# A change to a kernel

A Trainium2 kernel in raw Bass. Each change is traced through the code before it is run; then its result is given, and at the end why.

## The inputs

From the reference program:

~~~python
kernel_name = 'mk_adaln_attn_ffn_d1_seqx_r8_65ba74'
~~~

The reference program's inputs, by name, type and shape:

~~~text
x: float32 [4, 256, 256]
fside_BxSxS_0: float32 [4, 256, 256]
cond_512: float32 [4, 64]
L0_cond_w: float32 [256]
L0_cond_u: float32 [256]
L0_attn_Wq: float32 [256, 2048]
L0_attn_Wk: float32 [256, 512]
L0_attn_Wv: float32 [256, 512]
L0_attn_Wg: float32 [2048, 4]
L0_attn_Wd: float32 [512, 4]
L0_attn_Wo: float32 [2048, 256]
L0_cond2_w: float32 [256]
L0_cond2_u: float32 [256]
L0_ffn_gate_weight: float32 [64, 256]
L0_ffn_gate_up_weights: float32 [64, 256, 192]
L0_ffn_down_weights: float32 [64, 96, 256]
~~~

## The kernel

This version passes the check below. Parts that the changes do not touch are left out, as marked.

~~~python
from contextlib import ExitStack
import numpy as np
import concourse.bass as bass
from concourse import mybir
ALU = mybir.AluOpType
ACT = mybir.ActivationFunctionType
AX = mybir.AxisListType
F32 = mybir.dt.float32
F32R = mybir.dt.float32r
P = 128
KIB = 1024
BIG = float(2.0 ** 100)
# ... lines 13 to 17 left out
def adaln_attn_ffn(nc, x, side, cond, w1, u1, Wq, Wk, Wv, Wg, Wd, Wo, w2, u2, gate_w, gate_up, down, out):
    NB, T, C = x.shape
# ... lines 20 to 22 left out
    NTB = NT // P
    KV = Wg.shape[1]
    HD = P
    H = Wq.shape[1] // HD
    G = H // KV
    NE, _, I2 = gate_up.shape
    I = I2 // 2
    TD = cond.shape[1]
    TOPK = 8
    SCALE = float(HD) ** -0.5
    NU = NB * KV
# ... lines 34 to 40 left out
    empty_d = nc.dram_tensor("empty_rows", [NB, KV, T], F32, kind="Internal").ap()
    comb_d = nc.dram_tensor("combine_rows", [NE, NT], F32, kind="Internal").ap()
    with ExitStack() as ctx:
# ... lines 44 to 48 left out
        def sem(name):
            return ctx.enter_context(nc.semaphore(name))
# ... lines 51 to 73 left out
        wu = tiny("wu", [P, 8])
# ... lines 75 to 89 left out
        ekv = at("ekv", [P, CC, T], take(2 * KIB))
# ... lines 91 to 94 left out
        nb_ = at("nbk", [P, CC, T + 8], take(CC * (T + 8) * 4))
# ... lines 96 to 100 left out
        wqh = at("wqh", [P, CC, H * HD], take(16 * KIB), F32R)
        wql = at("wql", [P, CC, H * HD], take(16 * KIB), F32R)
# ... lines 103 to 128 left out
        wq_raw = at("wq_raw", [P, CC, H * HD], r1)
        pth = [at(f"pth{i}", [P, BANK], r1 + 4 * KIB * i, F32R) for i in range(3)]
        ptl = [at(f"ptl{i}", [P, BANK], r1 + 4 * KIB * i + 2 * KIB, F32R) for i in range(3)]
        emp = [at(f"emp{i}", [P, KV, P], r1 + 12 * KIB + 2 * KIB * i, F32R) for i in range(2)]
        side_tm = at("side_tm", [P, NTB, C], r3)
        x_tm = at("x_tm", [P, NTB, C], r3 + 8 * KIB)
# ... lines 135 to 137 left out
        gw_rows = at("gw_rows", [NE, C], row_off)
# ... lines 139 to 142 left out
        cond_b = at("cond_b", [P, NB * TD], k0)
# ... lines 144 to 172 left out
        combT = at("combT", [NE, NT], take(4 * KIB))
        rmx = at("rmx", [P, NTB], take(32))
        rtop = at("rtop", [P, NTB, TOPK], take(256))
        rs8 = at("rs8", [P, NTB], take(32))
# ... lines 177 to 184 stand in the diff
        turned_act = sem("turned_act")
        tf_sum = sem("tf_sum")
        tf_ready = sem("tf_ready")
        dec_ready = sem("dec_ready")
        wkv_hi, wkv_lo = sem("wkv_hi"), sem("wkv_lo")
        wq_hi, wq_lo = sem("wq_hi"), sem("wq_lo")
        dve_seq = sem("dve_seq")
        act_seq = sem("act_seq")
        cond_in = sem("cond_in")
        cond_exp = sem("cond_exp")
        cond_uv = sem("cond_uv")
        cond_scan = sem("cond_scan")
        cond_sum = sem("cond_sum")
        h_full, h_hi, h_lo = sem("h_full"), sem("h_hi"), sem("h_lo")
        proj_done, proj_hi, proj_lo = sem("proj_done"), sem("proj_hi"), sem("proj_lo")
        gate_exp = sem("gate_exp")
        bias_ready = sem("bias_ready")
# ... lines 202 to 207 stand in the diff
        ot_done, ot_copied = sem("ot_done"), sem("ot_copied")
        out_done, x_added = sem("out_done"), sem("x_added")
        gu_loaded = [sem("gu_loaded0"), sem("gu_loaded1")]
        w_hi, w_lo = sem("w_hi"), sem("w_lo")
        sig2_ready, h2_full, h2_hi, h2_lo = sem("sig2_ready"), sem("h2_full"), sem("h2_hi"), sem("h2_lo")
        rt_logits, rt_shift, rt_exp, rt_comb, rt_turned, rt_copied, rt_stored = (
            sem(n) for n in ("rt_logits", "rt_shift", "rt_exp", "rt_comb", "rt_turned", "rt_copied", "rt_stored"))
        wb_loaded = [sem(f"wb_loaded{j}") for j in range(FK)]
        u_ready = sem("u_ready")
        gu_done, silu_done, a_ready, a_hi, a_lo, dn_done = (
            sem(n) for n in ("gu_done", "silu_done", "a_ready", "a_hi", "a_lo", "dn_done"))
        y_ready, y_turned, y_copied, stored = (sem(n) for n in ("y_ready", "y_turned", "y_copied", "stored"))
        def round_projs(u):
            b, n = divmod(u, KV)
            r = [("Q", u + 2, i) for i in range(2)] if u + 2 < NU else []
# ... lines 223 to 229 stand in the diff
        order = {}
        for j in first_projs + [j for u in range(NU) for j in round_projs(u)]:
# ... lines 232 to 255 stand in the diff
            d = sum(s[0] in by_dve for s in startup[:k])
            return d, k - d
        block = ctx.enter_context(nc.Block())
# ... lines 259 to 279 stand in the diff
                sp.dma_start(bias_d[b].rearrange("n (t p) -> (n t) p", p=P), brow[:]).then_inc(rows_stored, 16)
                sp.wait_ge(empty_ready, b + 1)
                sp.dma_start(empty_d[b].rearrange("n (t p) -> (n t) p", p=P), erow[:]).then_inc(rows_stored, 16)
                sp.wait_ge(rows_stored, 32 * (b + 1))
                if b >= 2:
                    sp.wait_ge(logits, 3 * KV * (b - 1))
# ... lines 286 to 296 stand in the diff
            def load_wb(g, first=False):
                for j in range(FK):
                    if not first:
                        sp.wait_ge(a_ready, g * STEPS - STEPS + 2 * j + 2)
                    e0, r0 = divmod(j * P, I)
                    n0 = I - r0
                    for e, p0, p1 in ((e0, 0, n0), (e0 + 1, n0, P)):
                        sp.dma_start(wb[j][p0:p1, :], comb_d[bass.ds(g * EG + e, 1), :].to_broadcast([p1 - p0, NT])).then_inc(wb_loaded[j], 16)
# ... lines 305 to 319 left out
            for i in range(4):
                sp.wait_ge(y_copied, i + 1)
                sp.dma_start(tm(out, 0)[:, 0:2, :] if i == 0 else out.rearrange("b (j p) c -> p (b j) c", p=P)[:, 2 * i:2 * i + 2, :],
# ... lines 323 to 325 left out
        def _(pool):
# ... lines 327 to 330 left out
            def f32(a):
                return a.bitcast(F32)
            def cond_products(job):
                n = job_no[job]
                b = job[1]
                pool.wait_ge(cond_exp, n + 1)
                nc.gpsimd.tensor_tensor(eukv[:], euk[:], vT[:, :, b * T:(b + 1) * T], ALU.mult).then_inc(cond_uv, 1)
            def cond_sums(job):
                n = job_no[job]
                pool.wait_ge(cond_scan, n + 1)
                pool.wait_ge(cond_uv, n + 1)
# ... lines 342 to 348 stand in the diff
            def normalise(u):
                pool.wait_ge(recips, u + 1)
                for lg, c in ((lg0, 0), (lg1, 1)):
                    t = lg[u % 2]
# ... lines 353 to 379 stand in the diff
                for j in range(CC):
                    pool.wait_ge(w_hi, g * 3 + (j + 1))
                    src = gu_raw[par][:, :, j, :].rearrange("p e (s i) -> p s e i", s=2)
                    hi = f32(guh[par][:, j]).rearrange("p s (e i) -> p s e i", e=EG)
                    lo = gul[par][:, j].rearrange("p s (e i) -> p s e i", e=EG)
                    for s in range(2):
                        ins = nc.gpsimd.tensor_tensor(lo[:, s], src[:, s], hi[:, s], ALU.subtract)
                    ins.then_inc(w_lo, 1)
                pool.wait_ge(w_hi, g * 3 + 3)
                nc.gpsimd.tensor_tensor(dnl[par][:], dn_raw[par][:], f32(dnh[par][:]), ALU.subtract).then_inc(w_lo, 1)
# ... lines 390 to 395 left out
        def _(act):
# ... lines 397 to 403 left out
            copy = lambda o_, i_, s=1.0: nc.scalar.activation(o_, i_, ACT.Copy, scale=s)
            def empty_startup(k):
                what, a, c = startup[k]
                act.wait_ge(turned, k + 1)
                p = bank_of(k)
                if what == "x":
                    s_ = slice(a * BANK, (a + 1) * BANK)
                    act.wait_ge(turned, k + 1)
                    copy(xT[:, c, s_], p)
                    return nc.scalar.activation(sig[:, c, s_], p, ACT.Sigmoid)
                if what == "gw":
                    return copy(gwT[:], p[:, 0:CC * NE].rearrange("p (c e) -> p c e", c=CC))
                if what == "wq":
                    return copy(wT[:, 2 * a:2 * a + 2, :], p.rearrange("p (m c) -> p m c", m=2))
                if what == "wv":
                    return copy(wvT[:, 2 * a:2 * a + 2, :], p.rearrange("p (m c) -> p m c", m=2))
                return copy(wgd[:], p[:, 0:CC * 2 * KV].rearrange("p (c e) -> p c e", c=CC))
            def proj_hi_part(j):
                kind, i, h = j
                k = order[j]
                act.wait_ge(proj_done, k + 1)
                p = ps[:, k % 2, :]
                if kind == "Q":
                    if i == 0 and h == 0:
                        act.wait_ge(wkv_lo, 2)
                    copy(qh[:, 2 * h:2 * h + 2, :], p.rearrange("p (m t) -> p m t", m=2), -SCALE).then_inc(proj_hi, 1)
                elif kind == "K":
                    if i == 1 and h == 0:
                        act.wait_ge(turned, len(startup))
                    copy(kh[i % 2][:, 2 * h:2 * h + 2, :], p.rearrange("p (m t) -> p m t", m=2)).then_inc(proj_hi, 1)
                elif kind == "V":
                    copy(vh[i % 2][:, h, :], p).then_inc(proj_hi, 1)
                elif kind == "G":
                    copy(gd[:], p[:, 0:TB * 2 * KV].rearrange("p (t e) -> p t e", t=TB)).then_inc(proj_hi, 1)
                    act.wait_ge(proj_lo, k + 1)
                    nc.scalar.activation(gs[:], ge[:], ACT.Exp).then_inc(gate_exp, 1)
                else:
                    if i > 0:
                        act.wait_ge(rows_stored, 32 * i)
                    copy(brow[:], p[0:8, 0:P]).then_inc(proj_hi, 1)
            def cond_exps(job):
                act.wait_ge(cond_in, job_no[job] + 1)
                nc.scalar.activation(ek[:], ek[:], ACT.Exp)
                nc.scalar.activation(euk[:], euk[:], ACT.Exp).then_inc(cond_exp, 1)
            def h_hi_part(b):
                act.wait_ge(h_full, b + 1)
                copy(hh[:, b % 2], hf[:, b % 2]).then_inc(h_hi, 1)
            def softmax_exp(u):
                for i in range(3):
                    act.wait_ge(logits, 3 * u + i + 1)
                    heads = range(G) if i == 0 else range(2 * (i - 1), 2 * i)
                    for h in heads:
                        t = (lg0 if i == 0 else lg1)[u % 2][:, h, :]
                        c = h if i == 0 else G + h
# ... lines 458 to 511 stand in the diff
                if j < CC:
                    src = gu_raw[par][:, :, j, :].rearrange("p e (s i) -> p s e i", s=2)
                    dst = guh[par][:, j].rearrange("p s (e i) -> p s e i", e=EG)
                    for s in range(2):
                        ins = copy(dst[:, s], src[:, s])
                    ins.then_inc(w_hi, 1)
                else:
                    copy(dnh[par][:], dn_raw[par][:]).then_inc(w_hi, 1)
            for j in range(3):
                split_hi(0, 0, j)
            act.wait_ge(x_added, NU)
            for hf_ in range(2):
                s_ = slice(hf_ * HALF, (hf_ + 1) * HALF)
                nc.scalar.activation(sig2[:, :, s_], xT[:, :, s_], ACT.Sigmoid).then_inc(sig2_ready, 1)
            for hf_ in range(2):
                s_ = slice(hf_ * HALF, (hf_ + 1) * HALF)
                act.wait_ge(h2_full, hf_ + 1)
                copy(h2h[:, :, s_], h2f[:, :, s_]).then_inc(h2_hi, 1)
            act.wait_ge(rt_shift, 1)
            nc.scalar.activation(rex[:], rl[:], ACT.Exp).then_inc(rt_exp, 1)
            for i in range(2):
                act.wait_ge(rt_turned, i + 1)
                copy(combT[:, i * BANK:(i + 1) * BANK], ps[0:NE, 1 + i, :]).then_inc(rt_copied, 1)
            def ffn_pair(pp, first=False, last=False):
                for s in range(2 * STEPS):
# ... lines 537 to 547 left out
                    copy(ah[s % 2][:], aact[s % 2][:]).then_inc(a_hi, 1)
# ... lines 549 to 552 left out
            for i in range(4):
                act.wait_ge(y_turned, i + 1)
                copy(osb[:, 2 * i:2 * i + 2, :], ps[:, 4 + i, :].rearrange("p (t c) -> p t c", t=2)).then_inc(y_copied, 1)
        @block.vector
        def _(dve):
# ... lines 558 to 564 left out
            def empty_startup(k):
                what, a, c = startup[k]
                dve.wait_ge(turned, k + 1)
                if what == "side":
                    return V.tensor_copy(vT[:, c, a * BANK:(a + 1) * BANK], ps[:, k % 8, :])
                return V.tensor_copy(wu[:], ps[:, k % 8, 0:8])
            def cond_part(c, b, part):
                n = job_no[(c, b)]
                v = vT[:, :, b * T:(b + 1) * T]
                d = lambda cc: decay[:, c, cc, b:b + 1]
                if part == 0:
                    V.tensor_scalar(ek[:], v, EXP_CAP, None, ALU.min)
                    for cc in range(CC):
                        ucol = wu[:, 4 * c + 2 + cc:4 * c + 3 + cc]
                        ins = V.tensor_scalar(euk[:, cc, :], v[:, cc, :], ucol, EXP_CAP, ALU.add, ALU.min)
                    ins.then_inc(cond_in, 1)
                elif part == 1:
                    dve.wait_ge(cond_exp, n + 1)
                    link(V.tensor_tensor(ekv[:], ek[:], v, ALU.mult))
                    for cc in range(CC):
                        dd = d(cc).to_broadcast([P, T])
                        V.tensor_tensor_scan(out=nf[:, cc, :], data0=dd, data1=ekv[:, cc, :], initial=0.0, op0=ALU.mult, op1=ALU.add)
                        ins = V.tensor_tensor_scan(out=df[:, cc, :], data0=dd, data1=ek[:, cc, :], initial=0.0, op0=ALU.mult, op1=ALU.add)
                    link(ins)
# ... lines 589 to 605 stand in the diff
                        V.tensor_tensor(hf[:, b % 2], nf[:], sig[:, :, b * T:(b + 1) * T], ALU.mult).then_inc(h_full, 1)
                    else:
                        link(V.scalar_tensor_tensor(out=sig[:, :, b * T:(b + 1) * T], in0=nf[:], scalar=ofac[:, b:b + 1], in1=df[:], op0=ALU.mult, op1=ALU.mult))
            def rev(a):
                return a[:, ::-1]
            def h_lo_part(b):
                dve.wait_ge(h_hi, b + 1)
                V.tensor_tensor(hl[:, b % 2], hf[:, b % 2], f32(hh[:, b % 2]), ALU.subtract).then_inc(h_lo, 1)
            def proj_lo_part(j):
                kind, i, h = j
                k = order[j]
                dve.wait_ge(proj_hi, k + 1)
                p = ps[:, k % 2, :]
                if kind == "Q":
                    s_ = slice(2 * h, 2 * h + 2)
                    V.scalar_tensor_tensor(out=ql[:, s_, :], in0=p.rearrange("p (m t) -> p m t", m=2), scalar=-SCALE,
                                           in1=f32(qh[:, s_, :]), op0=ALU.mult, op1=ALU.subtract).then_inc(proj_lo, 1)
                elif kind == "K":
                    s_ = slice(2 * h, 2 * h + 2)
                    V.tensor_tensor(kl[i % 2][:, s_, :], p.rearrange("p (m t) -> p m t", m=2), f32(kh[i % 2][:, s_, :]),
                                    ALU.subtract).then_inc(proj_lo, 1)
                elif kind == "V":
                    V.tensor_tensor(vl[i % 2][:, h, :], p, f32(vh[i % 2][:, h, :]), ALU.subtract).then_inc(proj_lo, 1)
                elif kind == "G":
                    V.tensor_scalar(ge[:], gd[:, :, 0:KV], -1.0, SIG_CAP, ALU.mult, ALU.min).then_inc(proj_lo, 1)
                    dve.wait_ge(gate_exp, i + 1)
                    link(V.tensor_scalar(gs[:], gs[:], 1.0, None, ALU.add))
                    link(V.reciprocal(gs[:], gs[:]))
                    link(V.scalar_tensor_tensor(out=gs[:], in0=gs[:], scalar=FLT_MIN, in1=gs[:], op0=ALU.is_ge, op1=ALU.mult))
                    link(V.tensor_tensor(gb[:], gs[:], gd[:, :, KV:2 * KV], ALU.mult))
                    link(V.scalar_tensor_tensor(out=gs[:], in0=gb[:], scalar=FLT_MIN, in1=gb[:], op0=ALU.is_ge, op1=ALU.mult))
                    link(V.tensor_scalar(gb[:], gs[:], FLT_MIN, -BIG, ALU.is_ge, ALU.mult))
                    V.scalar_tensor_tensor(out=bneg[:].rearrange("p n t -> p t n"), in0=gb[:], scalar=BIG, in1=gs[:],
                                           op0=ALU.add, op1=ALU.subtract).then_inc(bias_ready, 1)
                else:
                    V.tensor_tensor_scan(out=bscan[:], data0=brow[:], data1=brow[:], initial=FLT_BIG, op0=ALU.min,
                                         op1=ALU.min).then_inc(proj_lo, 1)
                    dve.wait_ge(proj_lo, k + 1)
                    if i > 0:
                        dve.wait_ge(rows_stored, 32 * i)
                    V.tensor_scalar(erow[:], bscan[:], BIG / 2, 1.0 / T, ALU.is_ge, ALU.mult).then_inc(empty_ready, 1)
            def make_logits(u):
# ... lines 648 to 651 left out
                for i in range(3):
                    dve.wait_ge(scores, 3 * u + i + 1)
                    heads = range(G) if i == 0 else range(2 * (i - 1), 2 * i)
                    for h in heads:
                        if i == 0:
                            s, t, m, c = ps[:, 2, h * P:(h + 1) * P], lg0[u % 2][:, h, :], bm0[b % 2][:, n, :], h
                        else:
                            s, t, m, c = ps[:, 2 + i, (h % 2) * T:(h % 2 + 1) * T], lg1[u % 2][:, h, :], bm1[b % 2][:, n, :], G + h
                        ins = V.tensor_tensor_reduce(t, s, m, 1.0, FLT_BIG, ALU.add, ALU.min, mneg[:, u % 2, c:c + 1])
                    ins.then_inc(logits, 1)
            def row_sums(u):
                dve.wait_ge(exps, 3 * u + 3)
                link(V.scalar_tensor_tensor(out=rsum[:, u % 2, 0:G], in0=mneg[:, u % 2, 0:G], scalar=float(T - P) / BIG,
                                            in1=rsum[:, u % 2, 0:G], op0=ALU.mult, op1=ALU.add))
# ... lines 666 to 679 stand in the diff
            V.tensor_scalar(ofac[:], tf[:], 0.2, 0.8, ALU.mult, ALU.add)
            for c in range(2):
# ... lines 682 to 726 stand in the diff
                dve.wait_ge(sig2_ready, hf_ + 1)
                V.tensor_tensor(h2f[:, :, s_], sig2[:, :, s_], sig[:, :, s_], ALU.mult).then_inc(h2_full, 1)
            for hf_ in range(2):
                s_ = slice(hf_ * HALF, (hf_ + 1) * HALF)
                dve.wait_ge(h2_hi, hf_ + 1)
                V.tensor_tensor(h2l[:, :, s_], h2f[:, :, s_], f32(h2h[:, :, s_]), ALU.subtract).then_inc(h2_lo, 1)
# ... lines 733 to 735 left out
            V.tensor_tensor(rl[:], lgt, rmx[:].unsqueeze(2).to_broadcast([P, NTB, NE]), ALU.subtract).then_inc(rt_shift, 1)
# ... lines 737 to 743 left out
            link(V.tensor_tensor(rsel[:], rex[:], rrep[:], ALU.subtract))
            link(V.tensor_reduce(rs8[:], rsel[:], AX.X, ALU.add))
            link(V.reciprocal(ri8[:], rs8[:]))
            V.tensor_tensor(rcomb[:], rsel[:], ri8[:].unsqueeze(2).to_broadcast([P, NTB, NE]), ALU.mult).then_inc(rt_comb, 1)
            def ffn_pair(pp, first=False, last=False):
                for s in range(2 * STEPS):
# ... lines 750 to 754 left out
                    V.tensor_tensor(uact[s % 2][:], ps[:, 6 + s % 2, :], wb[j][:, half * HALF:(half + 1) * HALF], ALU.mult).then_inc(u_ready, 1)
                    dve.wait_ge(u_ready, q + 1)
                    dve.wait_ge(silu_done, q + 1)
                    V.tensor_tensor(aact[s % 2][:], sact[s % 2][:], uact[s % 2][:], ALU.mult).then_inc(a_ready, 1)
                    dve.wait_ge(a_hi, q + 1)
                    V.tensor_tensor(al[s % 2][:], aact[s % 2][:], f32(ah[s % 2][:]), ALU.subtract).then_inc(a_lo, 1)
# ... lines 761 to 765 left out
            for hf_ in range(2):
                for m in range(CC):
                    xs = xT[:, m, hf_ * HALF:(hf_ + 1) * HALF]
                    V.tensor_tensor(xs, ps[:, 2 * m + hf_, :], xs, ALU.add).then_inc(y_ready, 1)
        @block.tensor
        def _(pe):
# ... lines 772 to 777 left out
            for k, (what, a, c) in enumerate(startup):
                p = ps[:, k % 8, :]
                if k >= 8:
                    d_, a_ = emptied_before(k - 7)
                    pe.wait_ge(turned_dve, d_)
# ... lines 783 to 789 stand in the diff
                elif what == "wu":
                    pe.wait_ge(ld_wu, 64)
                    ins = T_(p[:, 0:8], wu_rows[:], 8)
                elif what == "gw":
                    pe.wait_ge(ld_gw, 16)
                    for i in range(CC):
                        ins = T_(p[:, i * NE:(i + 1) * NE], gw_rows[:, i * P:(i + 1) * P], NE)
                elif what in ("wq", "wv"):
                    pe.wait_ge(ld_wq if what == "wq" else ld_wkv, 16 if what == "wq" else 32)
                    raw, n = (wq_raw, H) if what == "wq" else (wv_raw, KV)
                    for m in range(2):
                        for cc in range(CC):
                            cols = raw[:, cc, :].rearrange("p (r m) -> p m r", m=n)[:, 2 * a + m, :]
                            ins = T_(p[:, (m * CC + cc) * P:(m * CC + cc + 1) * P], cols)
                else:
                    pe.wait_ge(ld_wg, 32)
                    pe.wait_ge(turned_act, sum(s[0] not in by_dve for s in startup) - 1)
                    for cc in range(CC):
                        for m in range(H):
                            nc.tensor.matmul(p[:, cc * 2 * KV:cc * 2 * KV + KV], wT[:, m, cc * P:(cc + 1) * P], wg_sb[:, m, :],
                                             start=(m == 0), stop=(m == H - 1))
                        for m in range(KV):
                            ins = nc.tensor.matmul(p[:, cc * 2 * KV + KV:(cc + 1) * 2 * KV], wvT[:, m, cc * P:(cc + 1) * P], wd_sb[:, m, :],
                                                   start=(m == 0), stop=(m == KV - 1))
                ins.then_inc(turned, 1)
            def proj(j):
                kind, i, h = j
# ... lines 817 to 819 left out
                if k == 0:
                    pe.wait_ge(turned_act, sum(s[0] not in by_dve for s in startup))
                    pe.wait_ge(turned_dve, 5)
                if k >= 2:
                    pe.wait_ge(proj_lo, k - 1)
                if kind == "G":
                    pe.wait_ge(h_full, b + 1)
                    for t in range(TB):
                        for cc in range(CC):
                            ins = nc.tensor.matmul(p[:, t * 2 * KV:(t + 1) * 2 * KV], hf[:, b % 2, cc, t * P:(t + 1) * P], wgd[:, cc, :],
                                                   start=(cc == 0), stop=(cc == CC - 1))
                elif kind == "B":
                    pe.wait_ge(bias_ready, b + 1)
                    ins = T_(p[0:8, 0:P], bneg[:].rearrange("p n t -> p (n t)"))
                elif kind == "V":
                    if i == 0:
                        pe.wait_ge(wkv_lo, 2)
                    pe.wait_ge(h_lo, b + 1)
                    for cc in range(CC):
                        s_ = slice(h * P, (h + 1) * P)
                        ins = mm3(p, (hh[:, b % 2, cc, s_], hl[:, b % 2, cc, s_]), (wvh[:, cc, :], wvl[:, cc, :]), cc == 0, cc == CC - 1)
# ... lines 841 to 848 stand in the diff
                            s_ = slice(head * HD, (head + 1) * HD)
                            ins = mm3(p[:, m * T:(m + 1) * T], (wh[:, cc, s_], wl[:, cc, s_]), (hh[:, b % 2, cc, :], hl[:, b % 2, cc, :]),
                                      cc == 0, cc == CC - 1)
                ins.then_inc(proj_done, 1)
            def make_scores(u):
                b, n = divmod(u, KV)
                pe.wait_ge(proj_lo, order[("Q", u, 1)] + 1)
                for i in range(3):
                    if u:
                        pe.wait_ge(logits, 3 * (u - 1) + i + 1)
                    heads = range(G) if i == 0 else range(2 * (i - 1), 2 * i)
                    for h in heads:
                        if i == 0:
                            o_, qs, kk = ps[:, 2, h * P:(h + 1) * P], slice(0, P), P
                        else:
                            o_, qs, kk = ps[:, 2 + i, (h % 2) * T:(h % 2 + 1) * T], slice(P, T), T
                        ins = mm3(o_, (qh[:, h, qs], ql[:, h, qs]), (kh[b % 2][:, n, 0:kk], kl[b % 2][:, n, 0:kk]), True, True)
                    ins.then_inc(scores, 1)
            def turn_probs(u):
                for i in range(3):
# ... lines 869 to 871 left out
                    for h in range(G):
                        src = lg0[u % 2][:, h, :] if i == 0 else lg1[u % 2][:, h, (i - 1) * P:i * P]
                        ins = T_(ps[:, 5 + i, h * P:(h + 1) * P], src)
                    ins.then_inc(pt_done, 1)
            def weigh_values(u):
                b, n = divmod(u, KV)
# ... lines 878 to 884 stand in the diff
                p3 = p.rearrange("p (g q) -> p g q", g=G)
                nc.tensor.matmul(p3, val(1)[0], e_, start=False, stop=False)
                nc.tensor.matmul(p3, val(1)[1], e_, start=False, stop=True).then_inc(ot_done, 1)
# ... lines 888 to 890 left out
            def project_out(u):
                b, n = divmod(u, KV)
                pe.wait_ge(ot_copied, 2 * u + 2)
                if u == 0:
                    pe.wait_ge(ld_wo, 16)
                for m in range(CC):
                    for h in range(G):
                        ins = nc.tensor.matmul(ps[:, 7, m * T:(m + 1) * T], wo_sb[:, n * G + h, m * P:(m + 1) * P], oT[:, h, :],
                                               start=(h == 0), stop=(h == G - 1))
                ins.then_inc(out_done, 1)
            for j in first_projs[:8]:
                proj(j)
            make_scores(0)
            for j in first_projs[8:]:
                proj(j)
            make_scores(1)
# ... lines 907 to 916 stand in the diff
                project_out(u)
            pe.wait_ge(h2_full, 2)
            for t in range(NTB):
                for cc in range(CC):
                    ins = nc.tensor.matmul(ps[:, 0, t * NE:(t + 1) * NE], h2f[:, cc, t * P:(t + 1) * P], gwT[:, cc, :],
                                           start=(cc == 0), stop=(cc == CC - 1))
            ins.then_inc(rt_logits, 1)
            pe.wait_ge(h2_lo, 2)
            def gate_up_step(pp, s, first=False):
# ... lines 926 to 931 left out
                for x_ in range(2):
                    for cc in range(CC):
                        ts = slice(half * HALF, (half + 1) * HALF)
                        fs = slice(j * P, (j + 1) * P)
                        ins = mm3(ps[:, 4 + 2 * x_ + s % 2, :], (guh[g][:, cc, x_, fs], gul[g][:, cc, x_, fs]),
                                  (h2h[:, cc, ts], h2l[:, cc, ts]), cc == 0, cc == CC - 1)
# ... lines 938 to 1005 left out
~~~

## The check

Each version is built for the chip and then run in the instruction-level simulator with its race detector on. The run must end, and the outputs must be finite and agree with the reference within bounds. A version can fail by a data race, a semaphore race, a deadlock, NaN or inf, wrong values, a read of memory that it has not written, or a refusal by the build. The simulator fills memory that was never written with NaN and refuses most reads of bytes that still belong to an earlier tile. The race detector takes semaphore waits and drains, with what follows from them, as order. Queue order serves between TensorE's matmuls and transposes, except in the row-tile case below; on another engine it does not order a compute instruction's write after an earlier compute instruction's read, whatever the distance. It also counts as data races, when nothing orders them, two engines on one PSUM bank and 32-partition quadrant, reads included; two matmuls from different row tiles of one tiling mode into one bank and quadrant; and two Pool instructions in which different Q7 cores both read or both write the same 16 partitions, the cores being counted from each operand's start partition. A wait on an engine's compute instruction covers its earlier compute instructions. Most reads of SBUF or PSUM bytes last written under another tensor's name are refused, padding included.

## Change 1, to the kernel above

~~~diff
--- before.py
+++ after.py
@@ -177,8 +177,9 @@
         ri8 = at("ri8", [P, NTB], take(32))
         osb = at("osb", [P, NTB, C], take(8 * KIB))
         assert o <= 206 * KIB, o / KIB
-        ld_side, ld_x, ld_cond, ld_wu, ld_gw, ld_wg, ld_wq, ld_wkv, ld_wo = (
-            sem(n) for n in ("ld_side", "ld_x", "ld_cond", "ld_wu", "ld_gw", "ld_wg", "ld_wq", "ld_wkv", "ld_wo"))
+        ld_side, ld_x = [sem("ld_side0"), sem("ld_side1")], [sem("ld_x0"), sem("ld_x1")]
+        ld_cond, ld_wu, ld_gw, ld_wg, ld_wq, ld_wkv, ld_wo = (
+            sem(n) for n in ("ld_cond", "ld_wu", "ld_gw", "ld_wg", "ld_wq", "ld_wkv", "ld_wo"))
         ident_ready = sem("ident_ready")
         turned = sem("turned")
         turned_dve = sem("turned_dve")
@@ -202,6 +203,7 @@
         empty_ready = sem("empty_ready")
         rows_stored = sem("rows_stored")
         bm_loaded = [sem("bm_loaded0"), sem("bm_loaded1")]
+        em_loaded = [sem("em_loaded0"), sem("em_loaded1")]
         bm_ready = sem("bm_ready")
         scores, logits, exps, recips, norms = (sem(n) for n in ("scores", "logits", "exps", "recips", "norms"))
         pt_done, pt_hi, pt_lo = sem("pt_done"), sem("pt_hi"), sem("pt_lo")
@@ -223,7 +225,7 @@
             if b + 1 < NB and n == 0:
                 r += [("G", b + 1, 0), ("K", b + 1, 0), ("K", b + 1, 1)]
             if b + 1 < NB and n == 1:
-                r += [("V", b + 1, 0), ("V", b + 1, 1), ("B", b + 1, 0)]
+                r += [("B", b + 1, 0), ("V", b + 1, 0), ("V", b + 1, 1)]
             return r
         first_projs = [("G", 0, 0), ("K", 0, 0), ("K", 0, 1), ("V", 0, 0), ("V", 0, 1), ("B", 0, 0),
                        ("Q", 0, 0), ("Q", 0, 1), ("Q", 1, 0), ("Q", 1, 1)]
@@ -232,24 +234,12 @@
             order[j] = len(order)
         jobs = [(0, 0), (0, 1), (0, 2), (0, 3), (1, 0), (1, 1), (1, 2), (1, 3)]
         job_no = {j: i for i, j in enumerate(jobs)}
+        PARTS = 5
+        round_jobs = [(c, b, part) for c, b in jobs[2:] for part in range(PARTS)]
         def round_parts(u):
-            if u < 4:
-                return [(0, 2, u)]
-            if u < 8:
-                return [(0, 3, u - 4), (1, 0, u - 4)]
-            k = (u - 8) * 2 if u < 12 else 8 + (u - 12)
-            return [(1, 1 + q // 4, q % 4) for q in ([k, k + 1] if u < 12 else [k])]
-        def round_parts(u):
-            if u < 4:
-                return [(0, 2, u)]
-            if u < 6:
-                return [(0, 3, 2 * (u - 4)), (0, 3, 2 * (u - 4) + 1)]
-            k = [0, 2, 4, 6, 8, 10, 11, 12, 13, 15][u - 6:]
-            q0 = k[0]
-            q1 = k[1] if len(k) > 1 else 16
-            return [(1, q // 4, q % 4) for q in range(q0, q1)]
-        startup = ([("side", 0, 0), ("side", 0, 1), ("wu", 0, 0), ("x", 0, 0), ("x", 0, 1),
-                    ("side", 1, 0), ("side", 1, 1), ("x", 1, 0), ("x", 1, 1), ("gw", 0, 0)]
+            return round_jobs[2 * u:2 * u + 1], round_jobs[2 * u + 1:2 * u + 2]
+        startup = ([("side", 0, 0), ("side", 0, 1), ("x", 0, 0), ("x", 0, 1), ("side", 1, 0), ("side", 1, 1),
+                    ("wu", 0, 0), ("x", 1, 0), ("x", 1, 1), ("gw", 0, 0)]
                    + [("wq", m, 0) for m in range(H // 2)] + [("wv", m, 0) for m in range(KV // 2)] + [("wgd", 0, 0)])
         by_dve = ("side", "wu")
         def emptied_before(k):
@@ -259,21 +249,19 @@
         @block.sync
         def _(sp):
             tm = lambda a, q: a.rearrange("b (j p) c -> p (b j) c", p=P)[:, 4 * q:4 * q + 4, :]
-            sp.dma_start(side_tm[:, 0:4, :], tm(side, 0)).then_inc(ld_side, 16)
+            sp.dma_start(side_tm[:, 0:4, :], tm(side, 0)).then_inc(ld_side[0], 16)
+            sp.dma_start(x_tm[:, 0:4, :], tm(x, 0)).then_inc(ld_x[0], 16)
+            sp.dma_start(cond_b[:], cond.rearrange("(o b) d -> o (b d)", o=1).to_broadcast([P, NB * TD])).then_inc(ld_cond, 16)
             for i, v in enumerate((w1, u1, w2, u2)):
                 sp.dma_start(wu_rows[2 * i:2 * i + 2, :], v.rearrange("(a p) -> a p", p=P)).then_inc(ld_wu, 16)
-            sp.dma_start(cond_b[:], cond.rearrange("(o b) d -> o (b d)", o=1).to_broadcast([P, NB * TD])).then_inc(ld_cond, 16)
-            sp.dma_start(x_tm[:, 0:4, :], tm(x, 0)).then_inc(ld_x, 16)
+            sp.dma_start(side_tm[:, 4:8, :], tm(side, 1)).then_inc(ld_side[1], 16)
+            sp.dma_start(x_tm[:, 4:8, :], tm(x, 1)).then_inc(ld_x[1], 16)
             sp.dma_start(wk_raw[:], Wk.rearrange("(a p) n -> p a n", p=P)).then_inc(ld_wkv, 16)
             sp.dma_start(wv_raw[:], Wv.rearrange("(a p) n -> p a n", p=P)).then_inc(ld_wkv, 16)
             sp.dma_start(wq_raw[:], Wq.rearrange("(a p) n -> p a n", p=P)).then_inc(ld_wq, 16)
-            sp.wait_ge(ld_side, 16)
-            sp.dma_start(side_tm[:, 4:8, :], tm(side, 1)).then_inc(ld_side, 16)
-            sp.wait_ge(ld_x, 16)
-            sp.dma_start(x_tm[:, 4:8, :], tm(x, 1)).then_inc(ld_x, 16)
+            sp.dma_start(gw_rows[:], gate_w).then_inc(ld_gw, 16)
             sp.dma_start(wg_sb[:], Wg.rearrange("(p m) n -> p m n", p=P)).then_inc(ld_wg, 16)
             sp.dma_start(wd_sb[:], Wd.rearrange("(p m) n -> p m n", p=P)).then_inc(ld_wg, 16)
-            sp.dma_start(gw_rows[:], gate_w).then_inc(ld_gw, 16)
             sp.dma_start(wo_sb[:], Wo.rearrange("(m p) n -> p m n", p=P)).then_inc(ld_wo, 16)
             for b in range(NB):
                 sp.wait_ge(proj_hi, order[("B", b, 0)] + 1)
@@ -286,11 +274,12 @@
                     sp.wait_ge(ot_done, 2 * KV * (b - 1))
                 else:
                     sp.wait_ge(turned, len(startup))
-                    sp.wait_ge(wq_lo, 1)
                 row = lambda d, n: d[b:b + 1, :, 0:n].to_broadcast([P, KV, n])
                 sp.dma_start(bm1[b % 2][:], row(bias_d, T)).then_inc(bm_loaded[b % 2], 16)
                 sp.dma_start(bm0[b % 2][:], row(bias_d, P)).then_inc(bm_loaded[b % 2], 16)
-                sp.dma_start(emp[b % 2][:].bitcast(F32), row(empty_d, P)).then_inc(bm_loaded[b % 2], 16)
+                if b < 2:
+                    sp.wait_ge(wq_lo, KV)
+                sp.dma_start(emp[b % 2][:].bitcast(F32), row(empty_d, P)).then_inc(em_loaded[b % 2], 16)
             def load_raw(g, par):
                 sp.dma_start(gu_raw[par][:], gate_up[bass.ds(g * EG, EG)].rearrange("e (a p) n -> p e a n", p=P)).then_inc(gu_loaded[par], 16)
                 sp.dma_start(dn_raw[par][:], down.rearrange("e i c -> (e i) c")[bass.ds(g * (EG * I), EG * I), :].rearrange("(f p) c -> p f c", p=P)).then_inc(gu_loaded[par], 16)
@@ -342,7 +331,7 @@
                 nc.gpsimd.tensor_tensor(nf[:], nf[:], eukv[:], ALU.add).then_inc(cond_sum, 1)
                 nc.gpsimd.tensor_tensor(df[:], df[:], euk[:], ALU.add).then_inc(cond_sum, 1)
             def masks(b):
-                pool.wait_ge(bm_loaded[b % 2], 48 * (b // 2 + 1))
+                pool.wait_ge(bm_loaded[b % 2], 32 * (b // 2 + 1))
                 for m in (bm0[b % 2][:], bm1[b % 2][:, :, P:T]):
                     nc.gpsimd.affine_select(out=m, in_=m, compare_op=ALU.is_ge, fill=BIG, base=0,
                                             pattern=[[0, KV], [-1, P]], channel_multiplier=1).then_inc(bm_ready, 1)
@@ -353,27 +342,34 @@
                     w = t.shape[2]
                     nc.gpsimd.tensor_tensor(t[:], t[:], rinv[:, u % 2, c * G:c * G + G].unsqueeze(2).to_broadcast([P, G, w]),
                                             ALU.mult).then_inc(norms, 1)
+            def wq_low(n):
+                pool.wait_ge(wq_hi, n + 1)
+                w = slice(n * G * HD, (n + 1) * G * HD)
+                nc.gpsimd.tensor_tensor(wql[:, :, w], wq_raw[:, :, w], f32(wqh[:, :, w]), ALU.subtract).then_inc(wq_lo, 1)
+            cond_products((0, 0))
             pool.wait_ge(wkv_hi, 1)
             nc.gpsimd.tensor_tensor(wkl[:], wk_raw[:], f32(wkh[:]), ALU.subtract).then_inc(wkv_lo, 1)
+            cond_sums((0, 0))
             pool.wait_ge(wkv_hi, 2)
             nc.gpsimd.tensor_tensor(wvl[:], wv_raw[:], f32(wvh[:]), ALU.subtract).then_inc(wkv_lo, 1)
-            cond_products((0, 0))
-            cond_sums((0, 0))
-            pool.wait_ge(wq_hi, 1)
-            nc.gpsimd.tensor_tensor(wql[:], wq_raw[:], f32(wqh[:]), ALU.subtract).then_inc(wq_lo, 1)
+            wq_low(0)
+            wq_low(1)
+            cond_products((0, 1))
             masks(0)
-            cond_products((0, 1))
             cond_sums((0, 1))
+            wq_low(2)
+            wq_low(3)
             normalise(0)
             for u in range(NU):
                 b, n = divmod(u, KV)
                 if u + 1 < NU:
                     normalise(u + 1)
-                for c, jb, part in round_parts(u):
-                    if part == 0:
-                        cond_products((c, jb))
-                    if part == 2:
-                        cond_sums((c, jb))
+                for slot in round_parts(u):
+                    for c, jb, part in slot:
+                        if part == 0:
+                            cond_products((c, jb))
+                        if part == 2:
+                            cond_sums((c, jb))
                 if n == 1 and b + 1 < NB:
                     masks(b + 1)
             def split_lo(g, par):
@@ -458,54 +454,60 @@
                         ins = nc.scalar.activation(t, t, ACT.Exp, bias=mneg[:, u % 2, c:c + 1], scale=-1.0,
                                                    accum_out=rsum[:, u % 2, c:c + 1])
                     ins.then_inc(exps, 1)
-            for k in (3, 4):
+            for k in (2, 3, 7, 8):
                 empty_startup(k).then_inc(turned_act, 1)
             act.wait_ge(tf_sum, 1)
             nc.scalar.activation(tf[:], tfsum[:], ACT.Sigmoid).then_inc(tf_ready, 1)
-            for k in (7, 8):
-                empty_startup(k).then_inc(turned_act, 1)
-            act.wait_ge(turned_dve, 3)
+            act.wait_ge(turned_dve, 5)
             wcols = wu[:].rearrange("p (i s c) -> p i s c", i=2, s=2)[:, :, 0, :]
             link(nc.scalar.activation(edec[:], wcols, ACT.Exp))
             nc.scalar.activation(edec[:], edec[:], ACT.Exp, scale=-1.0).then_inc(dec_ready, 1)
+            cond_exps((0, 0))
             act.wait_ge(ld_wkv, 32)
-            cond_exps((0, 0))
             copy(wkh[:], wk_raw[:]).then_inc(wkv_hi, 1)
             copy(wvh[:], wv_raw[:]).then_inc(wkv_hi, 1)
-            act.wait_ge(ld_wq, 16)
-            copy(wqh[:], wq_raw[:]).then_inc(wq_hi, 1)
-            for k in range(9, len(startup)):
+            for k in range(9, len(startup) - 3):
+                empty_startup(k).then_inc(turned_act, 1)
+            for n in range(KV):
+                w = slice(n * G * HD, (n + 1) * G * HD)
+                copy(wqh[:, :, w], wq_raw[:, :, w]).then_inc(wq_hi, 1)
+            for k in range(len(startup) - 3, len(startup)):
                 empty_startup(k).then_inc(turned_act, 1)
             h_hi_part(0)
-            for j in first_projs[:6]:
+            for j in first_projs[:8]:
                 proj_hi_part(j)
             cond_exps((0, 1))
-            for j in first_projs[6:8]:
-                proj_hi_part(j)
-            h_hi_part(1)
             softmax_exp(0)
             for j in first_projs[8:]:
                 proj_hi_part(j)
             softmax_exp(1)
+            h_hi_part(1)
             for u in range(NU):
+                early, late = round_parts(u)
                 for i in range(3):
                     act.wait_ge(pt_done, 3 * u + i + 1)
                     copy(pth[i][:], ps[:, 5 + i, :]).then_inc(pt_hi, 1)
                 projs = round_projs(u)
-                for j in projs[:2]:
+                nq = 2 if u + 2 < NU else 0
+                for c, jb, part in early:
+                    if part == 0:
+                        cond_exps((c, jb))
+                    if part == 4 and c == 0:
+                        h_hi_part(jb)
+                for j in projs[:nq]:
                     proj_hi_part(j)
                 for i in range(2):
                     act.wait_ge(ot_done, 2 * u + i + 1)
                     copy(oT[:, :, i * P:(i + 1) * P], ps[:, 5 + i, :].rearrange("p (g q) -> p g q", g=G)).then_inc(ot_copied, 1)
-                for j in projs[2:]:
+                for j in projs[nq:]:
                     proj_hi_part(j)
-                for c, jb, part in round_parts(u):
+                if u + 2 < NU:
+                    softmax_exp(u + 2)
+                for c, jb, part in late:
                     if part == 0:
                         cond_exps((c, jb))
-                    if part == 3 and c == 0:
+                    if part == 4 and c == 0:
                         h_hi_part(jb)
-                if u + 2 < NU:
-                    softmax_exp(u + 2)
             def split_hi(g, par, j):
                 if j == 0:
                     act.wait_ge(gu_loaded[par], (g // 2) * 32 + 32 if isinstance(g, int) else g * 16 + (32 - 16 * par))
@@ -589,17 +591,18 @@
                 elif part == 2:
                     for cc in range(CC):
                         dd = d(cc).to_broadcast([P, T])
-                        V.tensor_tensor_scan(out=nb_[:, cc, T - 1::-1] if False else rev(nb_[:, cc, 0:T]), data0=dd, data1=rev(ekv[:, cc, :]), initial=0.0, op0=ALU.mult, op1=ALU.add)
+                        V.tensor_tensor_scan(out=rev(nb_[:, cc, 0:T]), data0=dd, data1=rev(ekv[:, cc, :]), initial=0.0, op0=ALU.mult, op1=ALU.add)
                         ins = V.tensor_tensor_scan(out=rev(db_[:, cc, 0:T]), data0=dd, data1=rev(ek[:, cc, :]), initial=0.0, op0=ALU.mult, op1=ALU.add)
                     link(ins)
                     for cc in range(CC):
                         V.scalar_tensor_tensor(out=nf[:, cc, :], in0=nb_[:, cc, 1:T + 1], scalar=d(cc), in1=nf[:, cc, :], op0=ALU.mult, op1=ALU.add)
                         ins = V.scalar_tensor_tensor(out=df[:, cc, :], in0=db_[:, cc, 1:T + 1], scalar=d(cc), in1=df[:, cc, :], op0=ALU.mult, op1=ALU.add)
                     ins.then_inc(cond_scan, 1)
-                else:
+                elif part == 3:
                     dve.wait_ge(cond_sum, 2 * (n + 1))
                     link(V.tensor_scalar(df[:], df[:], 1e-8, None, ALU.max))
                     link(V.reciprocal(df[:], df[:]))
+                else:
                     if c == 0:
                         link(V.scalar_tensor_tensor(out=nf[:], in0=nf[:], scalar=ofac[:, b:b + 1], in1=df[:], op0=ALU.mult, op1=ALU.mult))
                         dve.wait_ge(turned_act, 4)
@@ -666,14 +669,14 @@
                 V.reciprocal(rinv[:, u % 2, :], rsum[:, u % 2, :]).then_inc(recips, 1)
             V.memset(nb_[:, :, T:T + 8], 0.0)
             link(V.memset(db_[:, :, T:T + 8], 0.0))
-            for k in (0, 1, 2):
+            for k in (0, 1):
                 empty_startup(k).then_inc(turned_dve, 1)
             dve.wait_ge(ld_cond, 16)
             V.tensor_reduce(tfsum[:], cond_b[:].rearrange("p (b d) -> p b d", b=NB), AX.X, ALU.add).then_inc(tf_sum, 1)
-            dve.wait_ge(turned_dve, 3)
+            for k in (4, 5, 6):
+                empty_startup(k).then_inc(turned_dve, 1)
+            dve.wait_ge(turned_dve, 5)
             cond_part(0, 0, 0)
-            for k in (5, 6):
-                empty_startup(k).then_inc(turned_dve, 1)
             dve.wait_ge(tf_ready, 1)
             dve.wait_ge(dec_ready, 1)
             link(V.tensor_scalar(dfac[:], tf[:], 0.5, 0.5, ALU.mult, ALU.add))
@@ -682,45 +685,44 @@
                 for cc in range(CC):
                     ins = V.tensor_scalar(decay[:, c, cc, :], dfac[:], edec[:, c, cc:cc + 1], None, ALU.mult)
             link(ins)
-            for part in (1, 2, 3):
+            for part in range(1, PARTS):
                 cond_part(0, 0, part)
             h_lo_part(0)
-            dve.wait_ge(turned_dve, 5)
-            for j in first_projs[:5]:
+            for j in first_projs[:8]:
                 proj_lo_part(j)
-            cond_part(0, 1, 0)
-            proj_lo_part(first_projs[5])
-            cond_part(0, 1, 1)
-            cond_part(0, 1, 2)
-            for j in first_projs[6:8]:
-                proj_lo_part(j)
-            cond_part(0, 1, 3)
-            h_lo_part(1)
+            for part in range(3):
+                cond_part(0, 1, part)
             make_logits(0)
             for j in first_projs[8:]:
                 proj_lo_part(j)
             row_sums(0)
             make_logits(1)
+            cond_part(0, 1, 3)
+            cond_part(0, 1, 4)
+            h_lo_part(1)
             for u in range(NU):
                 b, n = divmod(u, KV)
+                early, late = round_parts(u)
                 for i in range(3):
                     dve.wait_ge(pt_hi, 3 * u + i + 1)
                     V.tensor_tensor(ptl[i][:], ps[:, 5 + i, :], f32(pth[i][:]), ALU.subtract).then_inc(pt_lo, 1)
                 if u + 1 < NU:
                     row_sums(u + 1)
+                for part in early:
+                    cond_part(*part)
                 for j in round_projs(u):
                     proj_lo_part(j)
-                for part in round_parts(u):
-                    cond_part(*part)
                 if u + 2 < NU:
                     make_logits(u + 2)
+                for part in late:
+                    cond_part(*part)
                 dve.wait_ge(out_done, u + 1)
                 if u:
                     dve.wait_ge(x_added, u)
                 xs = xT[:, :, b * T:(b + 1) * T]
                 V.tensor_tensor(xs, ps[:, 7, :].rearrange("p (m t) -> p m t", m=CC), xs, ALU.add).then_inc(x_added, 1)
-                for c, jb, part in round_parts(u):
-                    if part == 3 and c == 0:
+                for c, jb, part in early + late:
+                    if part == 4 and c == 0:
                         h_lo_part(jb)
             for hf_ in range(2):
                 s_ = slice(hf_ * HALF, (hf_ + 1) * HALF)
@@ -783,7 +785,7 @@
                     if a_:
                         pe.wait_ge(turned_act, a_)
                 if what in ("side", "x"):
-                    pe.wait_ge(ld_side if what == "side" else ld_x, 16 * (a + 1))
+                    pe.wait_ge((ld_side if what == "side" else ld_x)[a], 16)
                     src = side_tm if what == "side" else x_tm
                     for i in range(4):
                         ins = T_(p[:, i * P:(i + 1) * P], src[:, 4 * a + i, c * P:(c + 1) * P])
@@ -841,8 +843,10 @@
                 else:
                     wh, wl = (wqh, wql) if kind == "Q" else (wkh, wkl)
                     pe.wait_ge(h_lo, b + 1)
-                    if k < 10:
-                        pe.wait_ge(wq_lo if kind == "Q" else wkv_lo, 1)
+                    if kind == "Q" and i < KV:
+                        pe.wait_ge(wq_lo, i + 1)
+                    if k < 3:
+                        pe.wait_ge(wkv_lo, 1)
                     for m in range(2):
                         head = (i % KV) * G + 2 * h + m if kind == "Q" else 2 * h + m
                         for cc in range(CC):
@@ -878,7 +882,7 @@
                 hd = slice(n * HD, (n + 1) * HD)
                 val = lambda t: (vh[b % 2][:, t, hd], vl[b % 2][:, t, hd])
                 pe.wait_ge(pt_lo, 3 * u + 1)
-                pe.wait_ge(bm_loaded[b % 2], 48 * (b // 2 + 1))
+                pe.wait_ge(em_loaded[b % 2], 16 * (b // 2 + 1))
                 p = ps[:, 5, :]
                 mm3(p, val(0), (pth[0][:], ptl[0][:]), True, False)
                 e_ = emp[b % 2][:, n:n + 1, :].to_broadcast([P, G, P])
@@ -907,10 +911,11 @@
             for u in range(NU):
                 turn_probs(u)
                 projs = round_projs(u)
-                for j in projs[:2]:
+                nq = 2 if u + 2 < NU else 0
+                for j in projs[:nq]:
                     proj(j)
                 weigh_values(u)
-                for j in projs[2:]:
+                for j in projs[nq:]:
                     proj(j)
                 if u + 2 < NU:
                     make_scores(u + 2)
~~~

### Trace

**1. Hunks, in order.**
- `ld_side`, `ld_x` become pairs of semaphores, and `em_loaded` is added.
- `round_projs` puts B before the two Vs.
- Condition jobs get `PARTS = 5`, and `round_parts(u)` returns an early and a late slot.
- `startup` moves "wu" from index 2 to 6.
- The SP loads are reordered, with two waits dropped. For the rows, the wait on `wq_lo` moves to `emp`, with threshold KV and its own semaphore.
- Pool: `masks` waits for 32; `wq_low(n)` splits wql four ways; jobs are reordered.
- ACT: startup order, wqh in four pieces, `cond_exps` and `h_hi_part` in early/late slots.
- DVE: part 3 is split into 3 and 4, with a new round order.
- PE: per-load waits, per-n `wq_lo` waits, `em_loaded`, and `nq`.

**2. Sizes.** `wqh` [P, CC, H*HD] in 16 KiB with CC=2 gives H=16. `emp` [P, KV, P] in 2 KiB gives KV=4. So G=4. There are jobs for b=0..3, so NB=4 and NU=16.

**3. Startup order.** The indices are side 0,1; x 2,3; side 4,5; wu 6; x 7,8; gw 9; wq 10–17; wv 18,19; wgd 20. DVE empties 0,1,4,5,6 and ACT empties 2,3,7,8 and 9–20. Each matches `by_dve` and runs in index order, so `emptied_before` still counts correctly. Does tf_sum close a loop? DVE sums after 0,1; ACT waits after 8; PE at k=8 needs only `turned_dve` 1. No loop. `turned_dve` 5 before `cond_part(0,0,0)` includes wu. Closed.

**4. Removed `act.wait_ge(ld_wq, 16)`.** Who orders wqh's read of `wq_raw`? ACT has emptied k=17, which needs `turned` 18. PE issued those turns after `pe.wait_ge(ld_wq ..., 16)`. The order follows through PE, and Pool's `wq_low` gets it through `wq_hi`. Closed.

**5. wql pieces.** Piece n covers columns 512n to 512n+511. Q of unit i uses head `(i % KV) * G + 2*h + m`, the same columns, and waits `wq_lo` i+1 for i<4. Q(2) at u=0 needs 3; Pool does `wq_low(2)` and `wq_low(3)` before `normalise(0)`. K at k=1,2 waits `wkv_lo` 1. Closed.

**6. Overlay of wq_raw.** pth/ptl and emp fill r1 to r1+16 KiB, which is all of wq_raw. emp[0] (12–14 KiB) is cc=1, n=2; emp[1] is n=3. `sp.wait_ge(wq_lo, KV)` covers both reads, the ACT one through `wq_hi`, and `turned` 21 covers PE. pth follows `normalise(0)`, which comes after `wq_low(3)`; the wait in `turn_probs` is in a line left out. bm0/bm1 cannot lie in the filled r1, and V's proj_hi already implies `wkv_lo` 2. Closed on what is printed.

**7. Counts on the row loads.** bm has two loads, 32 per use; emp has one, 16 per use, and `weigh_values` waits `16 * (b // 2 + 1)`. For b=2, SP waits `ot_done` 8, the end of units 0–3, before reloading slot 0. Closed.

**8. Deadlock at the start of the rounds.** Pool: `cond_products((0,1))` needs `cond_exp` 2, which ACT gives after eight projections. `masks(0)` needs B0's rows; SP loads bm before its `wq_lo` wait. `cond_sums((0,1))` needs DVE part 2, which stands before `make_logits(0)`. `h_lo_part(1)` needs ACT's `h_hi_part(1)` after `softmax_exp(1)`, which DVE's `make_logits(1)` has fed. No cycle.

**9. Round jobs by hand.** `round_jobs` runs (0,2) at indices 0–4, (0,3) at 5–9, (1,0) at 10–14, and so on to 29. Round u takes 2u early and 2u+1 late.
- (0,2) part 4 is index 4: u=2, early.
- (0,3) part 4 is index 9: u=4, late.
- The last, index 29, is u=14 late; u=15 takes empty slices.

G(2) at u=4 and G(3) at u=8 find their h in time.

**10. Is the h slot free when it is refilled?** `h_hi_part(b)` writes `hh[:, b % 2]`, and `h_lo_part(b)` writes `hl[:, b % 2]`. Readers include Q: `(hh[:, b % 2, cc, :], hl[:, b % 2, cc, :])`. The line setting b for Q in `proj` is left out, but i runs to 15 and there are four batches with `head = (i % KV) * G`, so b = i // 4.

Slot 0: the last readers of h(0) are Q(3), projected at u=1 by `("Q", u + 2, i)`. ACT writes h(2) at u=2 early, after `pt_done` 9, whose turns PE issued after Q(3). Safe.

Slot 1: h(1) is read by Q(4) to Q(7), projected at u=2, 3, 4, 5. h(3) is written at u=4 late, one round before Q(7). Under the removed schedule `(0, 3, ...)` ended at u=5, behind Q(7) in that round.

**11. Does anything hold h(3) back, or order it against Q(7)?** ACT at u=4 runs `softmax_exp(6)`, then
`if part == 4 and c == 0: h_hi_part(jb)`,
whose only wait is `h_full` 4. DVE's late `cond_part(0,3,4)` raises that at u=4. No printed wait there depends on Q(7).

In the other direction, PE at u=5 runs `turn_probs(5)` and then Q(7,0). Its printed waits are `proj_lo` k-1 (K(2,0) of u=4), `h_lo` b+1 = 2, met long ago, and none on `wq_lo` because i ≥ 4. norms for unit 5 come from `row_sums(5)` in DVE's u=4, before the late slot. So the ACT write of `hh[:, 1]` is unordered with PE's read of it in Q(7). The waits inside `turn_probs` are left out; bank reuse for ps 5–7 would be served by `ot_copied`, raised before the late slot. `hl[:, 1]` has the same fault: DVE's `h_lo_part(3)` ends u=4 and nothing printed makes Q(7) wait for `h_lo` 4.

If some hidden wait did order them, Q(7) would multiply by batch 3's h for a unit of batch 1, which gives wrong values. Either way the slot is overwritten too early.

**12. Remaining places.** B before V at n=1: `bias_ready` comes from G at n=0, and `rows_stored` 32·i is met by SP's earlier trip. `nq` is 2 whenever Q exists. Splitting part 3 keeps the `link` between the reciprocal and its use. The Pool and ACT operands of the wql and wqh pieces are SBUF slices of the old ones. No other fault.

**13. Forecast.** The certain fault is the refill of h slot 1 one round before its last reader. ACT's copy into `hh[:, 1]` and PE's Q(7) matmuls have no wait between them, so the race detector should object first; wrong values are the second way it would show.

Verdict before the run: it fails with a data race (chance of passing: 4 in 100).

### Result

The version failed with a data race.

~~~text
RaceCondition: Single-core race (core 0)
READ(hh_81) without proper synchronization with prior op WRITE(hh_81) which is Activation instruction #154, but this READ is only synchronized with Activation instructions through #145.
Prior Instruction I-854 : ACT Activation wait:S[h_full]>=4 out=[dt.float32r@hh_81_set+512:[[1024, 128], [1, 512]]] in=[dt.float32@hf_80_set+512:[[1024, 128], [1, 512]], 0, 1, 0] func=ActivationFunctionType.Copy  update:S[h_hi]++1
Current Instruction I-3542 :  PE Matmult wait:S[h_lo]>=2 out=[dt.float32@ps_set+512:[[4096, 128], [1, 256]]] in=[dt.float32r@hh_81_set+512:[[1024, 128], [1, 256]], dt.float32r@wqh_83_set+1536:[[4096, 128], [1, 128]]] start_tensor_calc=True stop_tensor_calc=False tile_size=(128, 128) tile_position=(0, 0) 
~~~

## Trying a fix

Steps 10 and 11 found this fault: the message's WRITE of `hh_81` (I-854, `h_full` >= 4) is `h_hi_part(3)` in round 4, and I-3542, a matmul waiting for `h_lo` >= 2, is a Q projection of batch 1. The repair must place both `h_hi_part(3)` and `h_lo_part(3)` behind Q(7) of round 5.

~~~diff
--- before.py
+++ after.py
@@ -493,6 +493,6 @@
                     if part == 0:
                         cond_exps((c, jb))
-                    if part == 4 and c == 0:
-                        h_hi_part(jb)
+                if u % KV == 2 and u // KV + 2 < NB:
+                    h_hi_part(u // KV + 2)
                 for j in projs[:nq]:
                     proj_hi_part(j)
@@ -507,6 +507,4 @@
                     if part == 0:
                         cond_exps((c, jb))
-                    if part == 4 and c == 0:
-                        h_hi_part(jb)
             def split_hi(g, par, j):
                 if j == 0:
@@ -722,7 +720,6 @@
                 xs = xT[:, :, b * T:(b + 1) * T]
                 V.tensor_tensor(xs, ps[:, 7, :].rearrange("p (m t) -> p m t", m=CC), xs, ALU.add).then_inc(x_added, 1)
-                for c, jb, part in early + late:
-                    if part == 4 and c == 0:
-                        h_lo_part(jb)
+                if n == 2 and b + 2 < NB:
+                    h_lo_part(b + 2)
             for hf_ in range(2):
                 s_ = slice(hf_ * HALF, (hf_ + 1) * HALF)
~~~

Batch 2 stays in round 2. Batch 3 is split in round 6, after ACT and DVE have consumed Q(7) through `proj_done` and `proj_hi` in round 5, and before K(3) in round 8. `hf` slot 1 keeps its data meanwhile. The removed `h_hi` wait in round 4 also ordered DVE's read of `nf`; the `link` calls before the next scan likely cover that. A second fault elsewhere in this large change remains the main risk. Chance of passing: 82 in 100.

The patched version passed the check.

The run confirms that no race or wrong value remains in the simulator; the patched version was not run on a chip. The patch cures the fault without a new wait: batch 3's split moves from round 4 to round 6. It gives up the split in the round where part 4 ends. Round 5, behind Q(7)'s `proj_hi_part`, would be early enough. That `link` covers the `nf` read rests on a left-out line. The `hl` move was not tested alone.

## Why change 1 failed

The rule comes from the check: a write and a read of the same bytes on different engines need an order that semaphore waits or drains give, directly or through other instructions. The passing kernel had it: (0,3) ended at u=5, where ACT ran Q(7)'s `proj_hi_part`, waiting for `proj_done`, before `h_hi_part`.

A chip could compute wrong values: the Trainium skill's architecture page calls unsynchronised access to the same memory a real hazard, and Q(7) could multiply by batch 3's h (not run).

The trace in hindsight. Steps 9 to 11 decided it and hold, apart from one aside in step 11: `ot_copied` serves the reuse of ps 5 and 6, but bank 7 is emptied by DVE's add from `ps[:, 7, :]`, which raises `x_added` after the late slot. A wait on that would still not cover ACT's copy into `hh[:, 1]`, so the conclusion stands. The result settles the doubt of step 10 about the left-out line that sets b (the printed wait is `S[h_lo]>=2`), and the doubt of step 11 about the left-out waits in `turn_probs`, since the read is synchronised only through ACT #145. The second fault, `hl[:, 1]` overwritten by `h_lo_part(3)`, was not reported; it is absent from the patched version, where that call stands at the end of u=6, behind Q(7)'s `proj_hi` of u=5. Steps 6 and 11 touched left-out lines and said so.

To carry over. When a change reschedules the producer or a reader of a double-buffered tile, number its jobs by round and compare the refill with the slot's last reader, then look for a wait that puts the refill after that reader.
